# Run-time choice between windowed and all-node scatter-add in a fused GNN layer (raw Bass, five engines)

A Trainium2 kernel in raw Bass, reviewed for correctness before it was run.

## The reference

~~~python
import numpy as np
import jax
import jax.numpy as jnp
def _softmax(x, axis=-1):
    return jax.nn.softmax(x, axis=axis)
def _gelu(x):
    return jax.nn.gelu(x, approximate=True)
def _silu(x):
    return jax.nn.silu(x)
def _sigmoid(x):
    return jax.nn.sigmoid(x)
def _layernorm(x, axis=-1, eps=1e-05):
    m = jnp.mean(x, axis=axis, keepdims=True)
    v = jnp.var(x, axis=axis, keepdims=True)
    return (x - m) / jnp.sqrt(v + eps)
def _scatter_add(tgt, idx, src, axis=0):
    return tgt.at[idx].add(src)
def _segment_sum(src, seg, n):
    return jax.ops.segment_sum(src, seg, n)
kernel_name = 'mk_gnn_resnorm_d1_gnn_r32_4e9b6c'
def setup_inputs(seed: int=0):
    np.random.seed(seed)
    _w = jnp.asarray
    def _rec_inputs():
        import jax
        import jax.numpy as jnp
        _gk = jax.random.key(seed)
        x = -0.000202 + 1 * jax.random.normal(jax.random.fold_in(_gk, 1), (3125, 128), jnp.float32)
        _s = jax.random.randint(jax.random.fold_in(_gk, 2), (25000,), 0, 3125, jnp.int32)
        _d = jax.random.randint(jax.random.fold_in(_gk, 3), (25000,), 0, 3125, jnp.int32)
        _loop = jnp.arange(3125, dtype=jnp.int32)
        src = jnp.concatenate([_s, _d, _loop])
        dst = jnp.concatenate([_d, _s, _loop])
        _o = jnp.argsort(dst, stable=True)
        src = src[_o]
        dst = dst[_o]
        edge_attr_128 = -8.513e-05 + 0.999844 * jax.random.normal(jax.random.fold_in(_gk, 12), (53125, 128), jnp.float32)
        return (x, src, dst, edge_attr_128)
    x, src, dst, edge_attr_128 = _rec_inputs()
    def _L0_gnn_setup():
        import jax, jax.numpy as jnp
        import numpy as np
        N_NODES = 50000
        N_EDGES = 20000
        EMB = 128
        BN_EPS = 1e-05
        key = jax.random.key(seed)
        ks = jax.random.split(key, 8)
        node_feat = jax.random.normal(ks[0], (N_NODES, EMB), dtype=jnp.float32)
        edge_feat = jax.random.normal(ks[1], (N_EDGES, EMB), dtype=jnp.float32)
        src = jax.random.randint(ks[2], (N_EDGES,), 0, N_NODES, dtype=jnp.int64)
        dst = jax.random.randint(ks[3], (N_EDGES,), 0, N_NODES, dtype=jnp.int64)
        eps = jnp.zeros((1,), dtype=jnp.float32)
        W1 = jax.random.normal(ks[4], (EMB, 2 * EMB), dtype=jnp.float32) * (1.0 / np.sqrt(EMB))
        b1 = jnp.zeros((2 * EMB,), dtype=jnp.float32)
        gamma = jnp.ones((2 * EMB,), dtype=jnp.float32)
        beta = jnp.zeros((2 * EMB,), dtype=jnp.float32)
        W2 = jax.random.normal(ks[5], (2 * EMB, EMB), dtype=jnp.float32) * (1.0 / np.sqrt(2 * EMB))
        b2 = jnp.zeros((EMB,), dtype=jnp.float32)
        return {'node_feat': node_feat, 'edge_feat': edge_feat, 'src': src, 'dst': dst, 'eps': eps, 'W1': W1, 'b1': b1, 'gamma': gamma, 'beta': beta, 'W2': W2, 'b2': b2}
    _L0_gnn_all = _L0_gnn_setup()
    _L0_gnn_in = {k: v for k, v in _L0_gnn_all.items() if k in ('eps', 'W1', 'b1', 'gamma', 'beta', 'W2', 'b2')}
    del _L0_gnn_all
    return {'x': x, 'src': src, 'dst': dst, 'edge_attr_128': edge_attr_128, 'L0_gnn_eps': _L0_gnn_in['eps'], 'L0_gnn_W1': _L0_gnn_in['W1'], 'L0_gnn_b1': _L0_gnn_in['b1'], 'L0_gnn_gamma': _L0_gnn_in['gamma'], 'L0_gnn_beta': _L0_gnn_in['beta'], 'L0_gnn_W2': _L0_gnn_in['W2'], 'L0_gnn_b2': _L0_gnn_in['b2']}
def reference(x, src, dst, edge_attr_128, L0_gnn_eps, L0_gnn_W1, L0_gnn_b1, L0_gnn_gamma, L0_gnn_beta, L0_gnn_W2, L0_gnn_b2):
    import jax
    import jax.numpy as jnp
    def _L0_gnn_ref(node_feat, edge_feat, src, dst, eps, W1, b1, gamma, beta, W2, b2):
        import jax, jax.numpy as jnp
        import numpy as np
        N_NODES = 50000
        N_EDGES = 20000
        EMB = 128
        BN_EPS = 1e-05
        msg = node_feat[src] + edge_feat
        neigh = jax.ops.segment_sum(msg, dst, num_segments=node_feat.shape[0])
        rst = (1.0 + eps[0]) * node_feat + neigh
        h = rst @ W1 + b1
        mean = jnp.mean(h, axis=0)
        var = jnp.var(h, axis=0)
        h = (h - mean) * jax.lax.rsqrt(var + BN_EPS) * gamma + beta
        h = jax.nn.relu(h)
        out = h @ W2 + b2
        return out
    x = _layernorm(x + _L0_gnn_ref(x, edge_attr_128, src, dst, L0_gnn_eps, L0_gnn_W1, L0_gnn_b1, L0_gnn_gamma, L0_gnn_beta, L0_gnn_W2, L0_gnn_b2), axis=-1)
    return x
_drawn_inputs = setup_inputs
def setup_inputs(seed=0):
    import zlib
    import numpy as np
    out = dict(_drawn_inputs(seed))
    spreads = {'L0_gnn_b1': (0.0, 0.1),
     'L0_gnn_gamma': (1.0, 0.2),
     'L0_gnn_beta': (0.0, 0.1),
     'L0_gnn_b2': (0.0, 0.1)}
    factors = {}
    for name, (base, spread) in spreads.items():
        noise = np.random.default_rng([zlib.crc32(name.encode()), seed]).standard_normal(out[name].shape)
        drawn = base * np.exp(spread * noise) if base else spread * noise
        out[name] = jnp.asarray(drawn.astype(out[name].dtype))
    for name, factor in factors.items():
        out[name] = (out[name] * factor).astype(out[name].dtype)
    return out
~~~

## The kernel before

This version passed the check below.

~~~python
from contextlib import ExitStack
import concourse.bass as bass
from concourse import mybir
ALU = mybir.AluOpType
ACT = mybir.ActivationFunctionType
AX_X = mybir.AxisListType.X
F32 = mybir.dt.float32
I32 = mybir.dt.int32
P = 128
BANK = 512
LN_EPS = 1e-5
BN_EPS = 1e-5
ROWS = 2
GROUP = P * ROWS
WIN = 20
CHUNK = 4
BODY = 8
PAD = 8192
def gnn_layer(nc, x, src, dst, edge, eps, w1, b1, gamma, beta, w2, b2, out):
    N, D = x.shape
    E = src.shape[0]
    H = w1.shape[1]
    HH = H // P
    NT = -(-N // P)
    NL = N - (NT - 1) * P
    NB = -(-N // BANK)
    Q = -(-E // (2 * GROUP))
    QW = 2 * GROUP
    QL = E - (Q - 1) * QW
    G = 2 * Q
    GL = E - (G - 1) * GROUP
    C = G // CHUNK
    T = G * ROWS
    STEPS = G // BODY
    assert D == P and H == HH * P and G % BODY == 0 and GL > 0 and Q <= P and 4 * Q <= BANK and QW - QL <= GL
    HJ = 2 * ROWS
    def width(b):
        return min(BANK, N - b * BANK)
    def rows_of(t):
        return NL if t == NT - 1 else P
    x_main = x[0:(NT - 1) * P, :].rearrange("(t p) d -> p t d", p=P)
    out_v = out[0:(NT - 1) * P, :].rearrange("(t p) d -> p t d", p=P)
    with ExitStack() as ctx:
        def sb(name, shape, dt=F32):
            return ctx.enter_context(nc.sbuf_tensor(name, shape, dt))
        def sem(name):
            return ctx.enter_context(nc.semaphore(name))
        xN = sb("xN", [P, NT, D])
        aggT = sb("aggT", [P, N + WIN])
        hT = sb("hT", [P, HH, N])
        yN = sb("yN", [P, NT, D])
        oN = sb("oN", [P, NT, D])
        w1_sb = sb("w1_sb", [P, H])
        w2_sb = sb("w2_sb", [P, HH, D])
        col = sb("col", [P, 3, HH])
        row = sb("row", [1, D + 1])
        ones = sb("ones", [P, P])
        diff = sb("diff", [P, P])
        ident = sb("ident", [P, P])
        iota_w = sb("iota_w", [P, CHUNK * ROWS, WIN])
        iota_b = sb("iota_b", [P, BANK])
        b2e = sb("b2e", [P, D + 1])
        srcq = sb("srcq", [Q, QW], I32)
        dstq = sb("dstq", [Q, QW], I32)
        srcf = sb("srcf", [Q, QW])
        dstf = sb("dstf", [Q, QW])
        dstm = sb("dstm", [Q, QW])
        ends = sb("ends", [Q, 4])
        endd = sb("endd", [Q, 4, Q])
        low = sb("low", [P, Q, 2])
        high = sb("high", [P, Q, 2])
        lowi = sb("lowi", [P, Q, 2], I32)
        span = sb("span", [P, 4])
        wide = sb("wide", [P, 1], I32)
        dcol = sb("dcol", [P, Q, HJ])
        rel = sb("rel", [P, T + CHUNK * ROWS])
        srci = sb("srci", [P, Q, HJ], I32)
        idx = sb("idx", [P, 2, CHUNK * ROWS], I32)
        ebuf = sb("ebuf", [P, 2, CHUNK, ROWS * D])
        gbuf = sb("gbuf", [P, BODY, ROWS, D])
        hit = sb("hit", [P, 2, CHUNK * ROWS, WIN])
        msg = sb("msg", [P, ROWS, D])
        hit_all = sb("hit_all", [P, NB, BANK])
        bst = sb("bst", [P, HH, NB, 6])
        bag = sb("bag", [P, HH, 2])
        sd = sb("sd", [P, HH])
        rsd = sb("rsd", [P, HH])
        scl = sb("scl", [P, HH])
        ms = sb("ms", [P, HH])
        sft = sb("sft", [P, HH])
        epsc = sb("epsc", [P, 2])
        rl = sb("rl", [P, 2, BANK])
        lst = sb("lst", [P, NT, 6])
        lag = sb("lag", [P, NT, 2])
        lsd = sb("lsd", [P, NT])
        lrs = sb("lrs", [P, NT])
        lnb = sb("lnb", [P, NT])
        warm = sb("warm", [1, 1])
        ps = ctx.enter_context(nc.psum_tensor("ps", [P, 8, BANK], F32))
        s_idx = sem("s_idx")
        s_idx1 = sem("s_idx1")
        s_fill = sem("s_fill")
        s_x = sem("s_x")
        s_w = sem("s_w")
        s_edge = [sem(f"s_edge{i}") for i in range(2)]
        s_tail = sem("s_tail")
        s_gat = [sem(f"s_gat{i}") for i in range(BODY)]
        s_cst = sem("s_cst")
        s_id = sem("s_id")
        s_pad = sem("s_pad")
        s_q = sem("s_q")
        s_end = sem("s_end")
        s_endd = sem("s_endd")
        s_bc = sem("s_bc")
        s_turn = sem("s_turn")
        s_b2e = sem("s_b2e")
        s_e1 = sem("s_e1")
        s_low = sem("s_low")
        s_dc = sem("s_dc")
        s_rel = sem("s_rel")
        s_srci = sem("s_srci")
        s_flag = sem("s_flag")
        s_xt = sem("s_xt")
        s_xs = sem("s_xs")
        s_xb = sem("s_xb")
        s_ix = sem("s_ix")
        s_hit = sem("s_hit")
        s_win = sem("s_win")
        s_acc = sem("s_acc")
        s_agg = sem("s_agg")
        s_ge = sem("s_ge")
        s_go = sem("s_go")
        s_gg = sem("s_gg")
        s_gx = sem("s_gx")
        s_gm = sem("s_gm")
        s_gh = sem("s_gh")
        s_gp = sem("s_gp")
        s_gz = sem("s_gz")
        s_h = sem("s_h")
        s_hc = sem("s_hc")
        s_bn = sem("s_bn")
        s_sd = sem("s_sd")
        s_sc = sem("s_sc")
        s_ra = sem("s_ra")
        s_rv = sem("s_rv")
        s_r0 = sem("s_r0")
        s_y = sem("s_y")
        s_yc = sem("s_yc")
        s_lg = sem("s_lg")
        s_lt = sem("s_lt")
        s_ls = sem("s_ls")
        s_lr = sem("s_lr")
        s_ln = sem("s_ln")
        s_o = sem("s_o")
        s_out = sem("s_out")
        block = ctx.enter_context(nc.Block())
        GX = 7
        edge_g = edge[0:(G - 1) * GROUP, :].rearrange("(g p j) d -> p g (j d)", p=P, j=ROWS)
        tail_r = GL // ROWS
        tail_v = edge[(G - 1) * GROUP:(G - 1) * GROUP + tail_r * ROWS, :].rearrange("(p j) d -> p (j d)", j=ROWS)
        tail_1 = edge[E - 1:E, :]
        @block.sync
        def _(sp):
            sp.dma_start(dstq[0:Q - 1, :], dst[0:(Q - 1) * QW].rearrange("(q c) -> q c", c=QW)).then_inc(s_idx, 16)
            sp.dma_start(dstq[Q - 1:Q, 0:QL], dst[(Q - 1) * QW:E].unsqueeze(0)).then_inc(s_idx, 16)
            sp.dma_start(dstq[Q - 1:Q, QL:QW], dst[E - (QW - QL):E].unsqueeze(0)).then_inc(s_idx, 16)
            sp.wait_ge(s_pad, 1)
            sp.dma_start(srcq[0:Q - 1, :], src[0:(Q - 1) * QW].rearrange("(q c) -> q c", c=QW)).then_inc(s_idx1, 16)
            sp.dma_start(srcq[Q - 1:Q, 0:QL], src[(Q - 1) * QW:E].unsqueeze(0)).then_inc(s_idx1, 16)
            sp.wait_ge(s_flag, 1)
            flag = sp.value_load(wide[0:1, 0:1], min_val=0, max_val=1)
            with sp.If(flag != 0):
                def group(g):
                    sp.dma_start(ebuf[:, 0, 0, :], edge_g[:, g, :]).then_inc(s_ge, 16)
                group(0)
                with sp.Fori(1, G - 1) as g:
                    sp.wait_ge(s_gm, g * 2)
                    group(g)
                sp.wait_ge(s_gm, (G - 1) * 2)
                sp.dma_start(ebuf[tail_r:tail_r + 1, 0, 0, 0:D], tail_1).then_inc(s_tail, 16)
                sp.wait_ge(s_tail, 16)
                sp.dma_start(ebuf[0:tail_r, 0, 0, :], tail_v).then_inc(s_ge, 16)
            with sp.Else():
                def chunk(c, k):
                    sp.dma_start(ebuf[:, k, :, :], edge_g[:, bass.ds(c * CHUNK, CHUNK), :]).then_inc(s_edge[k], 16)
                chunk(0, 0)
                chunk(1, 1)
                with sp.Fori(1, STEPS - 1) as i:
                    for k in range(2):
                        sp.wait_ge(s_win, i * BODY + (k + 1) * CHUNK - BODY)
                        chunk(i * 2 + k, k)
                sp.wait_ge(s_win, (C - 3) * CHUNK)
                chunk(C - 2, 0)
                sp.wait_ge(s_win, (C - 2) * CHUNK)
                sp.dma_start(ebuf[tail_r:tail_r + 1, 1, CHUNK - 1, 0:D], tail_1).then_inc(s_tail, 16)
                sp.dma_start(ebuf[0:tail_r, 1, CHUNK - 1, :], tail_v).then_inc(s_tail, 16)
                sp.wait_ge(s_tail, 32)
                sp.dma_start(ebuf[:, 1, 0:CHUNK - 1, :],
                             edge_g[:, (C - 1) * CHUNK:G - 1, :]).then_inc(s_edge[1], 16)
        @block.gpsimd
        def _(pool):
            nc.gpsimd.iota(diff[:, :], [[1, P]], base=0, channel_multiplier=-1,
                           allow_small_or_imprecise_dtypes=True).then_inc(s_cst, 1)
            nc.gpsimd.memset(ones[:, :], 1.0).then_inc(s_cst, 1)
            nc.gpsimd.iota(iota_w[:, :, :], [[0, CHUNK * ROWS], [1, WIN]], base=0, channel_multiplier=0,
                           allow_small_or_imprecise_dtypes=True).then_inc(s_cst, 1)
            nc.gpsimd.iota(iota_b[:, :], [[1, BANK]], base=0, channel_multiplier=0,
                           allow_small_or_imprecise_dtypes=True).then_inc(s_cst, 1)
            pool.wait_ge(s_flag, 1)
            flag = pool.value_load(wide[0:1, 0:1], min_val=0, max_val=1)
            src_c = srci[:, :, :].rearrange("p q k -> p (q k)")
            def gather(to, ix):
                pool.sem_inc(s_go, 1)
                return nc.gpsimd.indirect_dma_start(to, None, x[:, :], bass.IndirectOffsetOnAxis(ap=ix, axis=0))
            with pool.If(flag != 0):
                with pool.Fori(0, G) as g:
                    pool.wait_ge(s_gm, g * 2)
                    nc.gpsimd.tensor_copy(idx[:, 0, 0:ROWS], src_c[:, bass.ds(g * ROWS, ROWS)]).then_inc(s_gx, 1)
                    pool.wait_ge(s_gx, g + 1)
                    for j in range(ROWS):
                        gather(gbuf[:, 0, j, :], idx[:, 0, j:j + 1]).then_inc(s_gg, 16)
                    pool.wait_ge(s_gg, g * 32 + 32)
            with pool.Else():
                def body(i, first):
                    for a in range(2):
                        if not first:
                            for k in range(a * CHUNK, (a + 1) * CHUNK):
                                pool.wait_ge(s_gat[k], i * (16 * ROWS))
                        nc.gpsimd.tensor_copy(idx[:, a, :], src_c[:, bass.ds(i * (BODY * ROWS) + a * CHUNK * ROWS, CHUNK * ROWS)]).then_inc(s_ix, 1)
                        pool.wait_ge(s_ix, i * 2 + a + 1)
                        for k in range(a * CHUNK, (a + 1) * CHUNK):
                            if not first:
                                pool.wait_ge(s_win, i * BODY + (k + 1 - BODY))
                            for j in range(ROWS):
                                gather(gbuf[:, k, j, :],
                                       idx[:, a, (k - a * CHUNK) * ROWS + j:(k - a * CHUNK) * ROWS + j + 1]).then_inc(s_gat[k], 16)
                body(0, True)
                with pool.Fori(1, STEPS) as i:
                    body(i, False)
        @block.scalar
        def _(act):
            act.dma_start(xN[:, 0:NT - 1, :], x_main).then_inc(s_x, 16)
            act.dma_start(xN[0:NL, NT - 1, :], x[(NT - 1) * P:N, :]).then_inc(s_x, 16)
            act.dma_start(row[0:1, 0:D], b2.unsqueeze(0)).then_inc(s_w, 16)
            act.dma_start(row[0:1, D:D + 1], eps.unsqueeze(0)).then_inc(s_w, 16)
            act.dma_start(w1_sb[:, :], w1).then_inc(s_w, 16)
            act.dma_start(w2_sb[:, :, :], w2.rearrange("(h p) d -> p h d", p=P)).then_inc(s_w, 16)
            for k, v in enumerate((b1, gamma, beta)):
                act.dma_start(col[:, k, :], v.rearrange("(h p) -> p h", p=P),
                              allow_slow_non_contiguous=True).then_inc(s_w, 16)
            act.wait_ge(s_cst, 2)
            nc.scalar.activation(warm[0:1, 0:1], ones[0:1, 0:1], ACT.Sqrt).then_inc(s_r0, 1)
            act.wait_ge(s_e1, 2)
            for b in range(NB):
                act.wait_ge(s_xt, b + 1)
                nc.scalar.activation(aggT[:, b * BANK:b * BANK + width(b)], ps[:, b % 2, 0:width(b)], ACT.Copy,
                                     scale=b2e[:, D:D + 1]).then_inc(s_xs, 1)
            for b in range(NB):
                for h in range(HH):
                    n = b * HH + h
                    act.wait_ge(s_h, n + 1)
                    nc.scalar.activation(hT[:, h, b * BANK:b * BANK + width(b)], ps[:, n % 4, 0:width(b)],
                                         ACT.Identity, bias=col[:, 0, h:h + 1]).then_inc(s_hc, 1)
            act.wait_ge(s_bn, 2 * HH)
            nc.scalar.activation(sd[:, :], bag[:, :, 1], ACT.Sqrt, bias=epsc[:, 0:1]).then_inc(s_sd, 1)
            act.wait_ge(s_sc, 4)
            for b in range(NB):
                hb = hT[:, 0, b * BANK:b * BANK + width(b)]
                nc.scalar.activation(hb, hb, ACT.Relu, scale=scl[:, 0:1], bias=sft[:, 0:1]).then_inc(s_ra, 1)
            for b in range(NB):
                t0, t1 = 4 * b, min(4 * b + 4, NT)
                act.wait_ge(s_lg, t1)
                r = rows_of(t1 - 1)
                nc.scalar.activation(lsd[0:r, t0:t1], lag[0:r, t0:t1, 1], ACT.Sqrt,
                                     bias=epsc[0:r, 1:2]).then_inc(s_ls, 1)
                act.wait_ge(s_ln, b + 1)
                for t in range(t0, t1):
                    last = nc.scalar.activation(oN[0:rows_of(t), t, :], yN[0:rows_of(t), t, :], ACT.Identity,
                                                scale=lrs[0:rows_of(t), t:t + 1], bias=lnb[0:rows_of(t), t:t + 1])
                    last.then_inc(s_o, 1)
                act.wait_ge(s_o, t1)
                if t1 < NT:
                    act.dma_start(out_v[:, t0:t1, :], oN[:, t0:t1, :]).then_inc(s_out, 16)
                else:
                    act.dma_start(out[(NT - 1) * P:N, :], oN[0:NL, NT - 1, :]).then_inc(s_out, 16)
            assert NT == 4 * (NB - 1) + 1
            act.wait_ge(s_out, 16 * NB)
        @block.tensor
        def _(pe):
            pe.wait_ge(s_cst, 2)
            pe.wait_ge(s_w, 112)
            nc.tensor.matmul(ps[:, 6, 0:D + 1], ones[0:1, :], row[0:1, :], start=True, stop=True).then_inc(s_b2e, 1)
            pe.wait_ge(s_endd, 4)
            nc.tensor.matmul(ps[:, 2, 0:4 * Q], ones[0:Q, :], endd[:, :, :].rearrange("q k r -> q (k r)"),
                             start=True, stop=True).then_inc(s_bc, 1)
            pe.wait_ge(s_id, 1)
            pe.wait_ge(s_q, 5)
            for n, a in enumerate((dstm, srcf)):
                v = a[:, :].rearrange("q (h p j) -> q h j p", h=2, j=ROWS)
                for k in range(HJ):
                    last = nc.tensor.transpose(ps[:, 3 + n, k * Q:(k + 1) * Q], v[:, k // ROWS, k % ROWS, :],
                                               ident[0:Q, 0:Q])
                last.then_inc(s_turn, 1)
            pe.wait_ge(s_x, 32)
            for b in range(NB):
                if b >= 2:
                    pe.wait_ge(s_xs, b - 1)
                for t in range(4 * b, min(4 * b + 4, NT)):
                    r = rows_of(t)
                    k = (t - 4 * b) * P
                    last = nc.tensor.transpose(ps[:, b % 2, k:k + r], xN[0:r, t, :], ident[0:r, 0:r])
                last.then_inc(s_xt, 1)
            pe.wait_ge(s_flag, 1)
            flag = pe.value_load(wide[0:1, 0:1], min_val=0, max_val=1)
            with pe.If(flag != 0):
                pe.wait_ge(s_xs, NB)
                pe.wait_ge(s_gz, 1)
                pe.wait_ge(s_rel, 3)
                for b in range(NB):
                    last = nc.tensor.matmul(ps[:, b, :], msg[:, 0, :], iota_b[:, :], start=True, stop=False,
                                            skip_group_check=True)
                last.then_inc(s_gp, 1)
                with pe.Fori(0, G) as g:
                    for j in range(ROWS):
                        pe.wait_ge(s_gh, g * ROWS + j + 1)
                        for b in range(NB):
                            last = nc.tensor.matmul(ps[:, b, :], msg[:, j, :], hit_all[:, b, :], start=False,
                                                    stop=False, skip_group_check=True)
                        last.then_inc(s_gp, 1)
                for b in range(NB):
                    last = nc.tensor.matmul(ps[:, b, :], msg[:, 0, :], iota_b[:, :], start=False, stop=True,
                                            skip_group_check=True)
                last.then_inc(s_gp, 1)
            with pe.Else():
                with pe.Fori(0, STEPS) as i:
                    for k in range(BODY):
                        a = k // CHUNK
                        if k % CHUNK == 0:
                            pe.wait_ge(s_hit, i * 2 + (a + 1))
                            pe.wait_ge(s_edge[a], i * 16 + 16)
                        pe.wait_ge(s_acc, i * BODY + (k + 4))
                        pe.wait_ge(s_gat[k], i * (16 * ROWS) + 16 * ROWS)
                        w = ps[:, 4 + k % 4, 0:WIN]
                        for j in range(ROWS):
                            u = (k % CHUNK) * ROWS + j
                            nc.tensor.matmul(w, ebuf[:, a, k % CHUNK, j * D:(j + 1) * D], hit[:, a, u, :],
                                             start=(j == 0), stop=False)
                            last = nc.tensor.matmul(w, gbuf[:, k, j, :], hit[:, a, u, :],
                                                    start=False, stop=(j == ROWS - 1))
                        last.then_inc(s_win, 1)
            for b in range(NB):
                pe.wait_ge(s_agg, b + 1)
                for h in range(HH):
                    n = b * HH + h
                    if n >= 4:
                        pe.wait_ge(s_hc, n - 3)
                    nc.tensor.matmul(ps[:, n % 4, 0:width(b)], w1_sb[:, h * P:(h + 1) * P],
                                     aggT[:, b * BANK:b * BANK + width(b)], start=True, stop=True).then_inc(s_h, 1)
            for b in range(NB):
                pe.wait_ge(s_ra, b + 1)
                pe.wait_ge(s_rv, b + 1)
                if b < 4:
                    pe.wait_ge(s_hc, NB * HH)
                if b >= 4:
                    pe.wait_ge(s_yc, b - 3)
                for t in range(4 * b, min(4 * b + 4, NT)):
                    r = rows_of(t)
                    k = (t - 4 * b) * P
                    for h in range(HH):
                        last = nc.tensor.matmul(ps[0:r, b % 4, k:k + D], hT[:, h, t * P:t * P + r], w2_sb[:, h, :],
                                                start=(h == 0), stop=(h == HH - 1))
                last.then_inc(s_y, 1)
        @block.vector
        def _(dve):
            nc.vector.memset(srcq[:, :], -1).then_inc(s_pad, 1)
            dve.wait_ge(s_cst, 4)
            nc.vector.tensor_scalar(ident[:, :], diff[:, :], 0.0, None, ALU.is_equal).then_inc(s_id, 1)
            nc.vector.memset(rel[:, T:T + CHUNK * ROWS], -1.0).then_inc(s_rel, 1)
            nc.vector.memset(epsc[:, 0:1], BN_EPS).then_inc(s_id, 1)
            nc.vector.memset(epsc[:, 1:2], LN_EPS).then_inc(s_id, 1)
            nc.vector.memset(aggT[:, N:N + WIN], 0.0).then_inc(s_id, 1)
            dve.wait_ge(s_idx, 48)
            nc.vector.tensor_copy(dstf[:, :], dstq[:, :]).then_inc(s_q, 1)
            dve.wait_ge(s_q, 1)
            dv = dstf[:, :].rearrange("q (h c) -> q h c", h=2)
            nc.vector.tensor_reduce(ends[:, 0:2], dv, AX_X, ALU.min).then_inc(s_end, 1)
            nc.vector.tensor_reduce(ends[:, 2:4], dv, AX_X, ALU.max).then_inc(s_end, 1)
            dve.wait_ge(s_end, 2)
            dve.wait_ge(s_id, 4)
            for k in range(4):
                nc.vector.tensor_scalar(endd[:, k, :], ident[0:Q, 0:Q], ends[:, k:k + 1], None,
                                        ALU.mult).then_inc(s_endd, 1)
            dve.wait_ge(s_idx1, 32)
            dve.wait_ge(s_pad, 1)
            nc.vector.tensor_copy(srcf[:, :], srcq[:, :]).then_inc(s_q, 1)
            dve.wait_ge(s_q, 2)
            nc.vector.tensor_scalar(dstm[:, :], srcf[:, :], 0.0, float(PAD), ALU.min, ALU.mult).then_inc(s_q, 1)
            dve.wait_ge(s_q, 3)
            nc.vector.tensor_tensor(dstm[:, :], dstm[:, :], dstf[:, :], ALU.add).then_inc(s_q, 1)
            nc.vector.tensor_scalar(srcf[:, :], srcf[:, :], 0.0, None, ALU.max).then_inc(s_q, 1)
            dve.wait_ge(s_bc, 1)
            bc = ps[:, 2, 0:4 * Q].rearrange("p (k h q) -> p k q h", k=2, h=2)
            nc.vector.tensor_copy(low[:, :, :], bc[:, 0, :, :]).then_inc(s_low, 1)
            nc.vector.tensor_copy(high[:, :, :], bc[:, 1, :, :]).then_inc(s_low, 1)
            dve.wait_ge(s_low, 2)
            nc.vector.tensor_copy(lowi[:, :, :], low[:, :, :]).then_inc(s_low, 1)
            nc.vector.tensor_tensor(high[:, :, :], high[:, :, :], low[:, :, :], ALU.subtract).then_inc(s_low, 1)
            dve.wait_ge(s_low, 4)
            nc.vector.tensor_reduce(span[:, 0:1], high[:, :, :].rearrange("p q h -> p (q h)"), AX_X,
                                    ALU.max).then_inc(s_low, 1)
            dve.wait_ge(s_turn, 1)
            nc.vector.tensor_copy(dcol[:, :, :], ps[:, 3, 0:T].rearrange("p (k q) -> p q k", q=Q)).then_inc(s_dc, 1)
            dve.wait_ge(s_dc, 1)
            rel_v = rel[:, 0:T].rearrange("p (g j) -> p g j", j=ROWS)
            nc.vector.tensor_tensor(rel_v, dcol[:, :, :].rearrange("p q (h j) -> p (q h) j", j=ROWS),
                                    low[:, :, :].rearrange("p q h -> p (q h)").unsqueeze(2).to_broadcast([P, G, ROWS]),
                                    ALU.subtract).then_inc(s_rel, 1)
            dve.wait_ge(s_turn, 2)
            nc.vector.tensor_copy(srci[:, :, :], ps[:, 4, 0:T].rearrange("p (k q) -> p q k", q=Q)).then_inc(s_rel, 1)
            dve.wait_ge(s_low, 5)
            nc.vector.tensor_scalar(wide[:, :], span[:, 0:1], float(WIN), None, ALU.is_ge).then_inc(s_srci, 1)
            dve.wait_ge(s_rel, 3)
            dve.wait_ge(s_srci, 1)
            dve.wait_ge(s_b2e, 1)
            nc.vector.tensor_copy(b2e[:, :], ps[:, 6, 0:D + 1]).then_inc(s_e1, 1)
            dve.wait_ge(s_e1, 1)
            nc.vector.tensor_scalar(b2e[:, D:D + 1], b2e[:, D:D + 1], 1.0, None, ALU.add).then_inc(s_e1, 1)
            dve.wait_ge(s_e1, 2)
            nc.vector.memset(msg[:, :, :], 0.0).then_inc(s_gz, 1)
            dve.wait_ge(s_gz, 1)
            nc.vector.memset(span[:, 1:2], 0.0).then_inc(s_flag, 1)
            dve.wait_ge(s_xt, NB)
            for t in range(NT):
                nc.vector.tensor_tensor(xN[0:rows_of(t), t, :], xN[0:rows_of(t), t, :], b2e[0:rows_of(t), 0:D],
                                        ALU.add).then_inc(s_xb, 1)
            dve.wait_ge(s_xs, NB)
            flag = dve.value_load(wide[0:1, 0:1], min_val=0, max_val=1)
            with dve.If(flag != 0):
                dc = dcol[:, :, :].rearrange("p q k -> p (q k)")
                with dve.Fori(0, G) as g:
                    dve.wait_ge(s_ge, g * 16 + 16)
                    dve.wait_ge(s_gg, g * 32 + 32)
                    for j in range(ROWS):
                        dve.wait_ge(s_gp, g * ROWS + (j + 1))
                        nc.vector.tensor_tensor(msg[:, j, :], ebuf[:, 0, 0, j * D:(j + 1) * D], gbuf[:, 0, j, :],
                                                ALU.add).then_inc(s_gm, 1)
                        for b in range(NB):
                            last = nc.vector.tensor_scalar(hit_all[:, b, :], iota_b[:, :], float(b * BANK),
                                                           dc[:, bass.ds(g * ROWS + j, 1)], ALU.add, ALU.is_equal)
                        dve.wait_ge(s_gm, g * ROWS + (j + 1))
                        last.then_inc(s_gh, 1)
                dve.wait_ge(s_gp, G * ROWS + 2)
                for b in range(NB):
                    v = aggT[:, b * BANK:b * BANK + width(b)]
                    nc.vector.tensor_tensor(v, v, ps[:, b, 0:width(b)], ALU.add).then_inc(s_agg, 1)
            with dve.Else():
                low_c = lowi[:, :, :].rearrange("p q h -> p (q h)")
                def hits(c, a):
                    r = rel[:, bass.ds(c * (CHUNK * ROWS), CHUNK * ROWS)]
                    nc.vector.tensor_tensor(hit[:, a, :, :], iota_w[:, :, :],
                                            r.unsqueeze(2).to_broadcast([P, CHUNK * ROWS, WIN]),
                                            ALU.is_equal).then_inc(s_hit, 1)
                nc.vector.memset(span[:, 2:3], 0.0).then_inc(s_acc, 4)
                hits(0, 0)
                with dve.Fori(0, STEPS) as i:
                    for a in range(2):
                        hits(i * 2 + (a + 1), 1 - a)
                        for k in range(a * CHUNK, (a + 1) * CHUNK):
                            first = dve.value_load(low_c[0:1, bass.ds(i * BODY + k, 1)], min_val=0, max_val=N - 1)
                            dve.wait_ge(s_win, i * BODY + (k + 1))
                            dve.wait_ge(s_acc, i * BODY + (k + 4))
                            v = aggT[:, bass.ds(first, WIN)]
                            nc.vector.tensor_tensor(v, v, ps[:, 4 + k % 4, 0:WIN], ALU.add).then_inc(s_acc, 1)
                dve.wait_ge(s_acc, G + 4)
                nc.vector.memset(span[:, 3:4], 0.0).then_inc(s_agg, NB)
            for b in range(NB):
                for h in range(HH):
                    dve.wait_ge(s_hc, b * HH + h + 1)
                    nc.vector.bn_stats(bst[:, h, b, :], hT[:, h, b * BANK:b * BANK + width(b)]).then_inc(s_lt, 1)
            dve.wait_ge(s_lt, NB * HH)
            for h in range(HH):
                nc.vector.bn_aggr(bag[:, h, :], bst[:, h, :, :].rearrange("p b s -> p (b s)")).then_inc(s_bn, 2)
            dve.wait_ge(s_sd, 1)
            nc.vector.reciprocal(rsd[:, :], sd[:, :]).then_inc(s_sc, 1)
            dve.wait_ge(s_sc, 1)
            nc.vector.tensor_tensor(scl[:, :], rsd[:, :], col[:, 1, :], ALU.mult).then_inc(s_sc, 1)
            dve.wait_ge(s_sc, 2)
            nc.vector.tensor_tensor(ms[:, :], bag[:, :, 0], scl[:, :], ALU.mult).then_inc(s_sc, 1)
            dve.wait_ge(s_sc, 3)
            nc.vector.tensor_tensor(sft[:, :], col[:, 2, :], ms[:, :], ALU.subtract).then_inc(s_sc, 1)
            dve.wait_ge(s_sc, 4)
            for b in range(NB):
                r = rl[:, b % 2, 0:width(b)]
                hb = hT[:, 1, b * BANK:b * BANK + width(b)]
                if b >= 2:
                    dve.wait_ge(s_rv, b - 1)
                nc.vector.tensor_scalar(r, hb, scl[:, 1:2], sft[:, 1:2], ALU.mult, ALU.add).then_inc(s_lt, 1)
                dve.wait_ge(s_lt, NB * HH + b + 1)
                nc.vector.tensor_scalar(hb, r, 0.0, None, ALU.max).then_inc(s_rv, 1)
            dve.wait_ge(s_xb, NT)
            for b in range(NB):
                t0, t1 = 4 * b, min(4 * b + 4, NT)
                r = rows_of(t1 - 1)
                dve.wait_ge(s_y, b + 1)
                nc.vector.tensor_tensor(yN[0:r, t0:t1, :], ps[0:r, b % 4, 0:(t1 - t0) * D].rearrange("p (t d) -> p t d", d=D),
                                        xN[0:r, t0:t1, :], ALU.add).then_inc(s_yc, 1)
                dve.wait_ge(s_yc, b + 1)
                for t in range(t0, t1):
                    nc.vector.bn_stats(lst[0:r, t, :], yN[0:r, t, :]).then_inc(s_lr, 1)
                dve.wait_ge(s_lr, t1 + 2 * b)
                for t in range(t0, t1):
                    nc.vector.bn_aggr(lag[0:r, t, :], lst[0:r, t, :]).then_inc(s_lg, 1)
                dve.wait_ge(s_ls, b + 1)
                nc.vector.reciprocal(lrs[0:r, t0:t1], lsd[0:r, t0:t1]).then_inc(s_lr, 1)
                dve.wait_ge(s_lr, t1 + 2 * b + 1)
                nc.vector.scalar_tensor_tensor(out=lnb[0:r, t0:t1], in0=lag[0:r, t0:t1, 0], scalar=-1.0,
                                               in1=lrs[0:r, t0:t1], op0=ALU.mult, op1=ALU.mult).then_inc(s_lr, 1)
                dve.wait_ge(s_lr, t1 + 2 * b + 2)
                nc.vector.memset(span[:, 1:2], 0.0).then_inc(s_ln, 1)
_INS = ["x", "src", "dst", "edge_attr_128", "L0_gnn_eps", "L0_gnn_W1", "L0_gnn_b1", "L0_gnn_gamma",
        "L0_gnn_beta", "L0_gnn_W2", "L0_gnn_b2"]
def kernel(**inputs):
    import numpy as _np
    import concourse.bacc as _bacc
    from concourse import mybir as _mybir
    from concourse.bass_utils import run_bass_kernel_spmd as _run
    nc = _bacc.Bacc("TRN2", target_bir_lowering=False, num_devices=1)
    arrays, args = {}, []
    for name in _INS:
        a = _np.ascontiguousarray(inputs[name])
        arrays[f"in_{name}_dram"] = a
        args.append(nc.dram_tensor(f"in_{name}_dram", a.shape, _mybir.dt.from_np(a.dtype), kind="ExternalInput").ap())
    out = nc.dram_tensor("out_0_dram", tuple(inputs["x"].shape), _mybir.dt.float32, kind="ExternalOutput").ap()
    gnn_layer(nc, *args, out)
    r = _run(nc, [arrays], core_ids=[0])
    return r.results[0]["out_0_dram"]
~~~

## The change

The kernel gathers source rows, adds edge features and scatter-adds them into a transposed aggregate by one-hot matmuls, then runs linear, batch norm, ReLU, linear, residual and layer norm. Two scatter forms exist: a 20-column window per 256-edge group, and a general form that compares each destination with all 3125 nodes and accumulates in seven PSUM banks. The device computes the flag `wide` from the largest destination span of any group. This version sets the threshold to zero, so every input takes the general form, which makes no assumption about how destinations are spread.

~~~diff
--- before.py
+++ after.py
@@ -417,9 +417,9 @@
                                     ALU.subtract).then_inc(s_rel, 1)
             dve.wait_ge(s_turn, 2)
             nc.vector.tensor_copy(srci[:, :, :], ps[:, 4, 0:T].rearrange("p (k q) -> p q k", q=Q)).then_inc(s_rel, 1)
             dve.wait_ge(s_low, 5)
-            nc.vector.tensor_scalar(wide[:, :], span[:, 0:1], float(WIN), None, ALU.is_ge).then_inc(s_srci, 1)
+            nc.vector.tensor_scalar(wide[:, :], span[:, 0:1], 0.0, None, ALU.is_ge).then_inc(s_srci, 1)
             dve.wait_ge(s_rel, 3)
             dve.wait_ge(s_srci, 1)
             dve.wait_ge(s_b2e, 1)
             nc.vector.tensor_copy(b2e[:, :], ps[:, 6, 0:D + 1]).then_inc(s_e1, 1)
~~~

## The check

The check is the build for the chip, then a run in the instruction-level simulator with its race detector on. The run must end, and the outputs must be finite and agree with the reference within bounds. The ways it can end:

A. it passes
B. a data race: two accesses to the same memory (SBUF, PSUM or DRAM) that nothing orders, a PSUM bank conflict among them
C. a semaphore race: a wait that different increments can meet, or an increment or clear that is not ordered with a wait and can change what the wait sees
D. deadlock or hang: instructions wait on each other for ever, whether the build finds the cycle, the simulator stops, or the run times out
E. NaN or inf turns up in an output or on the way
F. wrong values: finite, but they differ from the reference by more than the check allows
G. a read of memory that was never written or still holds another tile's data, or an access out of bounds
H. the build refuses the kernel: no space, an operand or instruction that the hardware rules do not allow, or a check of the builder such as low-precision accumulation
I. the chip stops the program with an error

## The review, before the run

Sizes: N=3125, NT=25, NB=7 (last width 53), E=53125, Q=104, G=208, GL=133, T=416.

**What the edit does.** `span` is a max of (max − min), so it is at least 0 and `wide` is always 1. All five-engine control flow takes the `If` side (SP, Pool, PE, DVE; ACT has no branch). Both sides were already built, so the build sees only a different immediate. Everything inside `If(flag != 0)` now runs on these inputs for the first time.

**Flag publication: safe.** DVE waits `s_srci` 1 before the memset that raises `s_flag`. Every reader waits `s_flag`, or is DVE itself.

**Loop handshake: safe.**
- `s_gp` is 1 after the zeroing matmuls, then gains 1 per (g, j). DVE waits `g * ROWS + (j + 1)`, so PE has finished with `msg` and the single `hit_all` buffer before they are rewritten.
- PE waits `s_gh` at `g * ROWS + j + 1`. That increment sits on the last compare, which follows the `msg` add in DVE order. The later `dve.wait_ge(s_gm, ...)` does not gate it, so this relies on in-order completion. PE's transposes already rely on the same thing with `s_turn`.
- SP and Pool refill `ebuf` and `gbuf` at `s_gm >= 2g`, after both adds of group g−1. Pool waits `s_gg` for the full 32 before reusing `idx`.
- The closing count is 1+416+1=418, and DVE waits `G * ROWS + 2`=418. No hang.

**Tail and padding: safe.** 66 row pairs plus one edge land in order through `s_tail`. Stale rows are finite, and their destinations are shifted by −8192, so they match no column.

**PSUM on entry: safe.** Banks 0–6 are freed through `s_xs`, `s_gz` (after `s_e1` 2) and `s_rel` 3. `start=True` covers 128×512, so later matmuls accumulate.

**Leaving the branch: not safe.** DVE drains one bank per step and signals each step: `nc.vector.tensor_tensor(v, v, ps[:, b, 0:width(b)], ALU.add).then_inc(s_agg, 1)`. PE then runs `pe.wait_ge(s_agg, b + 1)` and writes `ps[:, n % 4, ...]` with `n = b * HH + h`.
- At b=0, PE needs only `s_agg` ≥ 1 (bank 0 drained), yet h=1 gives n=1 and writes bank 1. DVE's read of bank 1 is its second add, which signals `s_agg`=2.
- At b=1, PE needs `s_agg` ≥ 2 and writes banks 2 and 3. DVE's reads of those banks signal 3 and 4.
- The `s_hc` wait starts only at n=4.

Nothing orders PE's `start=True` write of bank 1, 2 or 3 after DVE's read of it. Likely timing may keep them apart, since an fp32 512-column matmul is slow, but no semaphore does. The Trainium skill's PSUM page says accesses by two engines to one bank and quadrant must be guarded by semaphore.

The windowed side escapes this. It accumulates in banks 4–7 and releases `s_agg` by NB at once after `s_acc` G+4.

**Values are wrong as well.** The closing matmul `nc.tensor.matmul(ps[:, b, :], msg[:, 0, :], iota_b[:, :], start=False, stop=True` assumes `msg[:, 0, :]` is zero, as in the opening one. By then it holds group 207's messages; no memset follows the loop. It adds Σₚ msg[p,0,d]·(n mod 512) to column n. With about 128 terms of variance near 2, that is roughly 16 × up to 511, thousands against true sums of order ten. The result is finite, and batch norm cannot remove a per-node ramp. A comparison would fail even without the race.

**Least trusted place:** the hand-over of banks 1–3 from DVE's drain to the first linear layer. The race detector sees it during the run, before outputs are compared. The false `msg` term is the second failure.

Chances: A 2, B 72, C 2, D 2, E 1, F 19, G 1, H 0.5, I 0.5.

Forecast: B

## The result

The version failed with a data race.

~~~text
PsumBankConflict: PSUM bank conflict (core 0): PE WRITE(ps) and the earlier DVE READ(ps) both use PSUM bank 1, partitions 0-31, and nothing orders them: the earlier instruction is DVE instruction #3385 and engine PE is only synchronized with DVE instructions through #3384. Two engines may not access one 2048-byte PSUM bank within the same 32-partition quadrant at the same time, reads included and whether or not their bytes overlap (here partitions 0-127 on DVE and 0-127 on PE): the bank is one single-ported RAM per partition and the hardware does not arbitrate. On trn2 the NEFF runs to completion and NRT reports TRAINIUM_NC_ERROR_TYPE_PSUM_COLLISION (NRT_EXEC_COMPLETED_WITH_ERR, code 1004), a colliding read can return corrupted data and a colliding Activation or DVE write is mostly dropped; measured for every pairing of a PE write, an Activation read or write and a DVE read or write in one block, clean across quadrants and across banks. Order the two with a semaphore wait, or put them on different banks. (neuron-cc's scheduler fences such pairs, in a pass concourse does not run; Tile serializes the accesses to each PSUM bank.)
Prior Instruction I-951 : DVE TensorTensor out=[dt.float32@aggT_set+512:[[3145, 128], [1, 512]]] in=[dt.float32@aggT_set+512:[[3145, 128], [1, 512]], dt.float32@ps_set+512:[[4096, 128], [1, 512]]] op=AluOpType.add  update:S[s_agg]++1
Current Instruction I-706 :  PE Matmult out=[dt.float32@ps_set+512:[[4096, 128], [1, 512]]] in=[dt.float32@aggT_set:[[3145, 128], [1, 512]], dt.float32@w1_sb_set+128:[[256, 128], [1, 128]]] start_tensor_calc=True stop_tensor_calc=True tile_size=(128, 128) tile_position=(0, 0)  update:S[s_h]++1
~~~

## The repair

A later version passed the same check. Against the failing version:

~~~diff
--- before.py
+++ after.py
@@ -55,6 +55,7 @@
         col = sb("col", [P, 3, HH])
         row = sb("row", [1, D + 1])
         ones = sb("ones", [P, P])
+        zeros = sb("zeros", [P, P])
         diff = sb("diff", [P, P])
         ident = sb("ident", [P, P])
         iota_w = sb("iota_w", [P, CHUNK * ROWS, WIN])
@@ -317,7 +318,7 @@
                 pe.wait_ge(s_gz, 1)
                 pe.wait_ge(s_rel, 3)
                 for b in range(NB):
-                    last = nc.tensor.matmul(ps[:, b, :], msg[:, 0, :], iota_b[:, :], start=True, stop=False,
+                    last = nc.tensor.matmul(ps[:, b, :], zeros[:, :], iota_b[:, :], start=True, stop=False,
                                             skip_group_check=True)
                 last.then_inc(s_gp, 1)
                 with pe.Fori(0, G) as g:
@@ -328,9 +329,10 @@
                                                     stop=False, skip_group_check=True)
                         last.then_inc(s_gp, 1)
                 for b in range(NB):
-                    last = nc.tensor.matmul(ps[:, b, :], msg[:, 0, :], iota_b[:, :], start=False, stop=True,
+                    last = nc.tensor.matmul(ps[:, b, :], zeros[:, :], iota_b[:, :], start=False, stop=True,
                                             skip_group_check=True)
                 last.then_inc(s_gp, 1)
+                pe.wait_ge(s_agg, NB)
             with pe.Else():
                 with pe.Fori(0, STEPS) as i:
                     for k in range(BODY):
@@ -426,7 +428,7 @@
             dve.wait_ge(s_e1, 1)
             nc.vector.tensor_scalar(b2e[:, D:D + 1], b2e[:, D:D + 1], 1.0, None, ALU.add).then_inc(s_e1, 1)
             dve.wait_ge(s_e1, 2)
-            nc.vector.memset(msg[:, :, :], 0.0).then_inc(s_gz, 1)
+            nc.vector.memset(zeros[:, :], 0.0).then_inc(s_gz, 1)
             dve.wait_ge(s_gz, 1)
             nc.vector.memset(span[:, 1:2], 0.0).then_inc(s_flag, 1)
             dve.wait_ge(s_xt, NB)
~~~

## Which parts matter

Each of these was run through the same check:

- only the part of the repair at lines 58 to 58 (from `diff = sb("diff", [P, P])`) of the failing version: failed with a data race, as before
- the repair without its part at lines 320 to 320 (from `last = nc.tensor.matmul(ps[:, b, :], msg[:, 0, :], iota_b[:, :], start`) of the failing version: read memory that it had not written, or went out of bounds ("RuntimeError: Attempt to read data for sbuf tensor msg (id: 41) accessed memory that's uninitialized")
- the repair without its part at lines 331 to 334 (from `last = nc.tensor.matmul(ps[:, b, :], msg[:, 0, :], iota_b[:, :], start`) of the failing version: failed with a data race, as before
- the repair without its part at lines 429 to 429 (from `nc.vector.memset(msg[:, :, :], 0.0).then_inc(s_gz, 1)`) of the failing version: read memory that it had not written, or went out of bounds ("RuntimeError: Attempt to read data for sbuf tensor zeros (id: 16) accessed memory that's uninitialized")

## Why

**The fault.** It lies where the general branch hands its PSUM banks to the first linear layer, in code the edit did not touch. `span` holds a maximum of (max − min), so with a threshold of 0.0 `wide` is always 1 and every input takes the `If(flag != 0)` side. The version before passed with the same hand-over code, so it must have taken the `Else` side on these inputs.

On the general side DVE empties one bank per step: `nc.vector.tensor_tensor(v, v, ps[:, b, 0:width(b)], ALU.add).then_inc(s_agg, 1)`. PE then runs `pe.wait_ge(s_agg, b + 1)` and, for both values of h, writes bank `n % 4` with `n = b * HH + h`. The wait counts node blocks, while the write goes to a bank numbered by n.

- b=0, h=0: n=0, bank 0. DVE's read of bank 0 raises `s_agg` to 1, so this one is ordered.
- b=0, h=1: n=1, bank 1. PE has only seen `s_agg` ≥ 1, but DVE's read of bank 1 raises it to 2.
- b=1: n=2 and 3 with `s_agg` ≥ 2. The reads of banks 2 and 3 raise it to 3 and 4.

From n=4 on, `s_agg` ≥ 3 already covers banks 0 and 1, and by n=6 `s_agg` ≥ 4 covers banks 2 and 3.

The message shows the n=1 case. I-951 reads `ps_set+512` and `aggT_set+512`, which is DVE's b=1 add. I-706 writes `ps_set+512` from `aggT_set` offset 0 and `w1_sb_set+128`, which is b=0, h=1. PE is synchronised through #3384, one DVE instruction short of the read, #3385.

**What removes it.** The line `pe.wait_ge(s_agg, NB)` at the end of PE's `If`. NB is 7 and DVE makes seven increments there, so all seven banks are read before any linear matmul starts. It cannot hang. PE raises `s_gp` to 418 just before this wait, and DVE's drain waits only on that, through `dve.wait_ge(s_gp, G * ROWS + 2)`. This is a real ordering, so it cures the race. The threshold stays at 0.0 in the version that passed.

The run without lines 331 to 334 races as before. That part also holds the closing matmul's new operand, but only the wait orders PE against DVE.

**The other lines.** They have no bearing on the race; they repair a value fault. The closing matmul used `msg[:, 0, :]` as if it were still zero, but after the loop it holds messages of the last group. Multiplied by `iota_b`, it adds a per-column ramp to the aggregate. The new `zeros` tile makes both bracketing matmuls add nothing.

Declaring `zeros` alone still races. The two uninitialised-read failures come from the repair's own shape: its memset fills `zeros` instead of `msg`, so leaving out the opening-matmul part reads an unwritten `msg`, and leaving out the memset part reads an unwritten `zeros`.

**Not settled.** The wait alone, with the closing matmul still on `msg`, was not run, so the wrong values rest on arithmetic. The conflicts on banks 2 and 3 follow from the counts; the run stopped at bank 1.

## On a chip

It could do harm: the Trainium skill's PSUM page says the chip does not arbitrate two engines on one bank and quadrant, so an overlap raises the collision error and a colliding read mostly returns wrong data. The tool message also names the collision error and says a colliding read can return corrupted data. Whether PE's second matmul would in fact overlap DVE's read of bank 1 depends on timing that nothing shown measures.

## The review in hindsight

The review named the race, the pair and the banks. The deciding step was setting the two indices side by side: "At b=0, PE needs only `s_agg` ≥ 1 (bank 0 drained), yet h=1 gives n=1 and writes bank 1." That is exactly the pair the tool printed. It also put the ramp from the closing matmul second, and the repair changes that operand too.

Two side remarks are weak. "Likely timing may keep them apart, since an fp32 512-column matmul is slow" rests on nothing shown.

The estimate of "roughly 16" treats the 128 messages as independent. For j=0 the last group has 67 real edges, so 61 padded rows all gather row 0 of `x`. Those add 61·x[0,d], which gives a typical sum nearer 60. The ramp is larger than stated, and the conclusion is the same.

## What to carry to other kernels

When a change makes a branch run that the passing inputs did not take, review the whole branch and its exit as new code; the earlier pass shows that it builds, not that it runs correctly. At each hand-over of PSUM banks, write out for every iteration which bank the consumer writes and which semaphore value that bank's last reader produces. A wait counted in one index need not protect a bank chosen by another. An operand used as a constant zero both before and after a loop should be a tile the loop never writes.
